# A change to a kernel

A Trainium2 kernel in raw Bass. Each change is traced through the code before it is run; then its result is given, and at the end why.

## The inputs

The reference program's inputs, by name, type and shape:

~~~text
L0_attn_hidden_states: float32 [2, 1024, 256]
L0_attn_Wx: float32 [128, 256]
L0_attn_bx: float32 [128]
L0_attn_Wz: float32 [512, 256]
L0_attn_bz: float32 [512]
L0_attn_conv_w: float32 [512, 1, 4]
L0_attn_conv_b: float32 [512]
L0_attn_WB: float32 [128, 256]
L0_attn_WC: float32 [512, 256]
L0_attn_Wdt_down: float32 [128, 256]
L0_attn_Wdt: float32 [512, 128]
L0_attn_bdt: float32 [512]
L0_attn_A_log: float32 [512, 16]
L0_attn_D: float32 [512]
L0_attn_Wout: float32 [256, 512]
L0_attn_bout: float32 [256]
L0_ffn_gate_kernel: float32 [256, 8]
L0_ffn_w0_kernel: float32 [8, 256, 512]
L0_ffn_w1_kernel: float32 [8, 256, 512]
L0_ffn_wo_kernel: float32 [8, 512, 256]
L0_c: float32 [2, 256]
L0_wmod: float32 [256, 1536]
~~~

## The kernel

This version passes the check below. Parts that the changes do not touch are left out, as marked.

~~~python
from contextlib import ExitStack
import numpy as np
import concourse.bass as bass
from concourse import mybir
F32 = mybir.dt.float32
BF16 = mybir.dt.bfloat16
U32 = mybir.dt.uint32
I32 = mybir.dt.int32
ALU = mybir.AluOpType
ACT = mybir.ActivationFunctionType
AX = mybir.AxisListType
P = 128
NB = 2
L = 1024
DM = 256
DIN = 512
DXB = 128
DS = 16
DC = 4
NE = 8
MLP = 512
T = NB * L
NT = T // P
NTB = L // P
KD = DM // P
CH = DIN // P
HF = 512
BLK = P // DS
GRP = 64
NBK = GRP // BLK
NG = NB * DIN // GRP
# ... lines 32 to 42 stand in the diff
        def sb(name, shape, dt=F32):
            return ctx.enter_context(nc.sbuf_tensor(name, shape, dt))
        def sem(name):
            return ctx.enter_context(nc.semaphore(name))
        xs_dram = nc.dram_tensor("expert_in_scratch", (NS * P, DM), F32, kind="Internal").ap()
        ys_dram = nc.dram_tensor("expert_out_scratch", (NS * P, DM), F32, kind="Internal").ap()
# ... lines 49 to 51 left out
        PS = ctx.enter_context(nc.psum_tensor("PS", [P, 8, HF], F32))
        x_tok = sb("x_tok", [P, NT, DM])
        hT = sb("hT", [P, KD, T])
        uT = sb("uT", [P, NB * CH, L])
        col = sb("col", [P, NCOL])
        bdt2 = sb("bdt2", [P, CH])
# ... lines 58 to 67 stand in the diff
        row = sb("row", [P, DM])
        gate_sb = sb("gate_sb", [P, KD, NE])
        wz_sb = sb("wz_sb", [P, KD, DIN])
        wout_sb = sb("wout_sb", [P, CH, DM])
        w12 = sb("w12", [P, 4, NT])
        posu = sb("posu", [P, 2, NT], U32)
        etab = sb("etab", [P, NS], I32)
        nhalf = sb("nhalf", [P, NT])
        stat = sb("stat", [P, NT, 6])
        mv = sb("mv", [P, NT, 2])
        rstd = sb("rstd", [P, NT])
# ... lines 79 to 81 left out
        def carve(area, size):
            at = [0]
            def take(n, dt=F32):
                words = n if dt is not BF16 else n // 2
                a = area[:, at[0]:at[0] + words]
                at[0] += words
                assert at[0] <= size, at[0]
                return a if dt is F32 else a.bitcast(dt)
            return take
        take = carve(Y, NB * CH * L)
        xn = take(2 * 4 * DM).rearrange("p (r t n) -> p r t n", r=2, t=4)
# ... lines 93 to 100 left out
        take = carve(pool, POOL)
# ... lines 102 to 115 left out
        take = carve(pool, POOL)
# ... lines 117 to 125 left out
        take = carve(pool, POOL)
        w0_sb = take(NE * KD * MLP).rearrange("p (e k n) -> p e k n", e=NE, k=KD)
        w1_sb = take(NE * KD * MLP).rearrange("p (e k n) -> p e k n", e=NE, k=KD)
        v_st = take(2 * DIN).rearrange("p (r k n) -> p r k n", r=2, k=CH)
        x2n = take(2 * DM).rearrange("p (r n) -> p r n", r=2)
        x2m = take(2 * DM).rearrange("p (r n) -> p r n", r=2)
# ... lines 132 to 140 stand in the diff
        tri = take(P, BF16)
        ones = take(P, BF16)
        tots = take(NT * NE).rearrange("p (t n) -> p t n", t=NT)
        pre = take((NT + 1) * NE).rearrange("p (t n) -> p t n", t=NT + 1)
        cnt = take(NE)
        cnti = take(NE, I32)
        off = take(NE + 1)
# ... lines 148 to 151 left out
        ef = take(NS)
        h2row = hT[:, :, :].rearrange("p k n -> p (k n)").rearrange("p (t n) -> p t n", t=NT)
        wo_sb = Y[:, :].rearrange("p (e k n) -> p e k n", e=NE, k=KM)
        take = carve(uT[:, :, :].rearrange("p c n -> p (c n)"), NB * CH * L)
# ... lines 156 to 160 left out
        yo = take(2 * DM).rearrange("p (r n) -> p r n", r=2)
        back_rows = pool[:, 0:2 * NT * DM].rearrange("p (r t n) -> p r t n", r=2, t=NT)
        x_in, small_in, w_in, sels_in = sem("x_in"), sem("small_in"), sem("w_in"), sem("sels_in")
        silu_c, c_wide, mod_mm, mod_step = sem("silu_c"), sem("c_wide"), sem("mod_mm"), sem("mod_step")
        col_done, zero_done, nhalf_done = sem("col_done"), sem("zero_done"), sem("nhalf_done")
        stat_done, aggr_done, rstd_done = sem("stat_done"), sem("aggr_done"), sem("rstd_done")
        xn_done, turned, h_done = sem("xn_done"), sem("turned"), sem("h_done")
        six_mm, six_copied, x_mm, dt_mm = (sem(n) for n in ("six_mm", "six_copied", "x_mm", "dt_mm"))
        xpad_done, u_done, conv_step = sem("xpad_done"), sem("u_done"), sem("conv_step")
        sp_abs, sp_exp, sp_w, sp_ln, sp_k, sp_sub, sp_min = (
            sem(n) for n in ("sp_abs", "sp_exp", "sp_w", "sp_ln", "sp_k", "sp_sub", "sp_min"))
        dt_free, delta_done, du_done = sem("dt_free"), sem("delta_done"), sem("du_done")
        hi_done, r1_done, mid_done, lo_done = (sem(n) for n in ("hi_done", "r1_done", "mid_done", "lo_done"))
        parts_out = [sem(f"parts_out{r}") for r in range(4)]
        B_out, C_out = sem("B_out"), [sem("C_out0"), sem("C_out1")]
        a_over, b_over, c_over, passed = sem("a_over"), sem("b_over"), sem("c_over"), sem("passed")
        sel_done, stk_free = sem("sel_done"), sem("stk_free")
        stk_in, brep_in = [sem("stk_in0"), sem("stk_in1")], [sem("brep_in0"), sem("brep_in1")]
        crep_in = [sem(f"crep_in{h}") for h in range(4)]
# ... lines 180 to 202 stand in the diff
        @block.sync
        def _(sp):
            sp.dma_start(x_tok[:, :, :], x_dram).then_inc(x_in, 16)
            sp.dma_start(cT_sb, cT.rearrange("(k p) n -> p k n", p=P)).then_inc(small_in, 16)
# ... lines 207 to 213 stand in the diff
            for dst, src in ((wdd_sb, wdd), (wx_sb, wx), (wB_sb, wB), (wC_sb, wC), (wz_sb[:, :, :], wz),
                             (wout_sb[:, :, :], wout), (gate_sb[:, :, :], gate)):
                sp.dma_start(dst, src.rearrange("(k p) n -> p k n", p=P)).then_inc(w_in, 16)
# ... lines 217 to 224 stand in the diff
            for r in range(2):
                sp.sem_inc(C_out[r], 16)
            sp.sem_inc(B_out, 16)
            with sp.Fori(0, NB) as b:
                def C_to_dram(c):
                    sp.wait_ge(six_copied, b * SIX + (2 + c + 2))
                    sp.dma_start(C_dram[bass.ds(b * DIN + c * P, P), :], C_st[:, c % 2, :]).then_inc(C_out[c % 2], 16)
                sp.wait_ge(six_copied, b * SIX + 3)
                sp.dma_start(B_dram[bass.ds(b * DXB, P), :], B_st).then_inc(B_out, 16)
# ... lines 234 to 249 left out
            sp.sem_inc(stk_free, 2)
            sp.sem_inc(ysum_done, 2 * NBK)
# ... lines 252 to 269 left out
            for dst, src in ((w0_sb, w0), (w1_sb, w1)):
                for e in range(NE):
                    sp.dma_start(dst[:, e], src[e].rearrange("(k p) n -> p k n", p=P)).then_inc(w01_in, 16)
            sp.wait_ge(c_over, 4)
            for e in range(NE):
                sp.dma_start(wo_sb[:, e], wo[e].rearrange("(k p) n -> p k n", p=P)).then_inc(wo_in, 16)
# ... lines 276 to 298 stand in the diff
            pe.wait_ge(c_wide, KD * NB)
            for j in range(6 * KD):
                for k in range(KD):
                    m = pe.matmul(PS[:, 0, NB * j:NB * j + NB], wmod_sb[:, k, P * j:P * j + P], sc[:, k, :],
# ... lines 303 to 310 left out
            pe.sem_inc(h_done, 4)
# ... lines 312 to 321 left out
            pe.sem_inc(six_copied, 1)
            pe.sem_inc(dt_free, 1)
            pe.sem_inc(xpad_done, 2)
            with pe.Fori(0, NB) as b:
                def project(bank, k_chunks, w, rhs, done):
# ... lines 327 to 329 left out
                    m.then_inc(done, 1)
# ... lines 331 to 361 left out
            pe.sem_inc(sz_done, 2)
# ... lines 363 to 370 left out
            pe.sem_inc(scan_done, 2)
            pe.sem_inc(dbu_done, 2)
            pe.sem_inc(exp_done, 1)
            pe.sem_inc(yev_done, 1)
            def front(g2, r, k):
# ... lines 376 to 389 left out
                if k == NBK - 1:
                    pe.wait_ge(dl_mm, n)
                    pe.sem_inc(stk_free, 1)
# ... lines 393 to 411 left out
            for r in range(2):
                for k in range(NBK):
                    if k + LAG < NBK:
                        front(NG // 2 - 1, r, k + LAG)
                    elif r == 0:
                        front(NG // 2 - 1, 1, k + LAG - NBK)
# ... lines 418 to 438 stand in the diff
            pe.matmul(PS[:, 7, 0:NT * NE], ones, ohs, start=True, stop=True).then_inc(count_mm, 1)
            pe.drain().then_inc(c_over, 1)
            def turn(s2, r):
                pe.wait_ge(xg_in[r], s2 * 16 + 16)
                pe.wait_ge(xT_done, s2 * 2 + (r + 1))
                for k in range(KD):
                    m = pe.transpose(PS[:, 0, P * k:P * k + P], xg[:, r, P * k:P * k + P], ident[:, :])
                m.then_inc(xT_mm, 1)
            def expert_of(s2, r):
                return pe.value_load(etab[0:1, bass.ds(s2 * 2 + r, 1)], min_val=0, max_val=NE - 1)
            def hidden(s2, r):
# ... lines 450 to 460 stand in the diff
                for k in range(KM):
                    m = pe.transpose(PS[:, 1, P * k:P * k + P], inter[:, r, P * k:P * k + P], ident[:, :])
                m.then_inc(iT_mm, 1)
            def outward(s2, r):
                e = expert_of(s2, r)
                pe.wait_ge(iT_done, s2 * 2 + (r + 2))
                pe.wait_ge(yo_done, s2 * 2 + (r + 1))
                for k in range(KM):
                    m = pe.matmul(PS[:, 6 + r, 0:DM], intT[:, r, k, :],
                                  wo_sb[:, bass.ds(e, 1), k, :].rearrange("p e n -> p (e n)"), start=k == 0, stop=k == KM - 1)
                m.then_inc(oe_mm, 1)
            pe.wait_ge(c_over, 4)
            pe.wait_ge(w01_in, 16 * 2 * NE)
            pe.wait_ge(wo_in, 16 * NE)
            pe.sem_inc(xT_done, 1)
            pe.sem_inc(inter_done, 2)
            pe.sem_inc(iT_done, 1)
            pe.sem_inc(yo_done, 2)
# ... lines 479 to 496 stand in the diff
            act.activation(sc, cT_sb, ACT.Silu).then_inc(silu_c, 1)
            for b in range(NB):
                act.activation(negA[:, b, :], col[:, AL:NCOL], ACT.Exp).then_inc(col_done, 1)
            act.wait_ge(mod_step, 3)
            with act.Fori(0, NB) as b:
                for j in range(2):
                    act.wait_ge(turned, b * 2 + (j + 1 + 2))
                    for k in range(KD):
                        act.activation(hT[:, k, bass.ds(b * L + j * HF, HF)], PS[:, 4 + 2 * j + k, :], ACT.Identity,
                                       bias=modc[:, k, bass.ds(b, 1)], scale=modc[:, KD + k, bass.ds(b, 1)]).then_inc(h_done, 1)
            act.wait_ge(zero_done, 2)
            with act.Fori(0, NB) as b:
                def copy_six(use, dst):
                    act.wait_ge(six_mm, b * SIX + (use + 1))
                    act.activation(dst, pair(6), ACT.Copy).then_inc(six_copied, 1)
# ... lines 512 to 521 left out
                def exp_abs(c):
# ... lines 523 to 526 left out
                    act.activation(spa[:, c % 2, :], spa[:, c % 2, :], ACT.Exp, scale=-1.0).then_inc(sp_exp, 1)
# ... lines 528 to 533 left out
                def hi(i):
# ... lines 535 to 542 left out
                    act.activation(parts[:, i % 4, 0, :], src, ACT.Copy).then_inc(hi_done, 1)
                def mid(i):
                    act.wait_ge(r1_done, b * ITEMS + (i + 1 + 3))
                    act.activation(parts[:, i % 4, 1, :], r1[:, i % 2, :], ACT.Copy).then_inc(mid_done, 1)
# ... lines 547 to 596 left out
            act.activation(sel[0:96], sels_f[0:96], ACT.Copy).then_inc(sel_done, 1)
            act.sem_inc(prod_done, 2)
            decay = negA[:, :, :].rearrange("p b n -> p (b n)")
            with act.Fori(0, NG // 2) as g2:
                for n in range(2 * NBK):
                    act.wait_ge(dl_mm, g2 * (2 * NBK) + (n + 1))
                    act.wait_ge(scan_done, g2 * (2 * NBK) + (n + 1))
                    act.activation(da[:, n % 2, :], pair(0), ACT.Exp,
# ... lines 605 to 613 stand in the diff
            act.drain().then_inc(c_over, 1)
            def take_rows(s2, r):
                act.wait_ge(xT_mm, s2 * 2 + (r + 1))
                act.wait_ge(h01_mm, s2 * 2 + (r + 1))
# ... lines 618 to 624 stand in the diff
                act.wait_ge(oe_mm, s2 * 2 + (r + 3))
                act.wait_ge(yo_out[r], s2 * 16 + 16)
                act.activation(yo[:, r, :], PS[:, 6 + r, 0:DM], ACT.Copy).then_inc(yo_done, 1)
            act.wait_ge(c_over, 4)
            act.sem_inc(h01_mm, 2)
            for r in range(2):
                act.sem_inc(yo_out[r], 16)
# ... lines 632 to 646 stand in the diff
            dve.wait_ge(silu_c, 1)
            for k in range(KD):
                for b in range(NB):
                    dve.tensor_scalar(sc_wide[:, k, b, :], ident[:, :], 0.0, sc[:, k, b:b + 1], ALU.mult, ALU.add).then_inc(c_wide, 1)
            dve.memset(zrow[:, :], 0.0).then_inc(zero_rows, 1)
# ... lines 652 to 654 left out
            dve.tensor_scalar(bdt2[:, :], col[:, BDT:BDT + CH], 2.0, None, ALU.mult).then_inc(zero_done, 1)
            dve.wait_ge(col_done, NB)
            dve.tensor_scalar(negA[:, :, :], negA[:, :, :], -1.0, None, ALU.mult).then_inc(col_done, 1)
            dve.wait_ge(x_in, 16)
            with dve.Fori(0, NT) as t:
                dve.bn_stats(stat[:, bass.ds(t, 1), :], x_tok[:, bass.ds(t, 1), :]).then_inc(stat_done, 1)
            dve.wait_ge(stat_done, NT)
            for t in range(NT):
                dve.bn_aggr(mv[:, t, :], stat[:, t, :]).then_inc(aggr_done, 1)
            dve.wait_ge(mod_mm, 1)
            dve.tensor_copy(modc[:, :, :], PS[:, 0, 0:6 * KD * NB].rearrange("p (j b) -> p j b", b=NB)).then_inc(mod_step, 1)
            dve.wait_ge(mod_step, 1)
            for n, j in ((1, KD), (2, 4 * KD)):
                dve.tensor_scalar(modc[:, j:j + KD, :], modc[:, j:j + KD, :], 1.0, None, ALU.add).then_inc(mod_step, 1)
            dve.tensor_copy(grow[:, :, :, :].rearrange("p b i n -> p (b i n)"),
                            PS[:, 1:5, :].rearrange("p a n -> p (a n)")).then_inc(mod_step, 1)
            dve.wait_ge(mod_step, 4)
            gates = grow[:, :, 0:2, :].rearrange("p b i n -> p b (i n)")
            dve.tensor_scalar(grow[:, :, 2, :], grow[:, :, 2, :], 1.0, None, ALU.add).then_inc(mod_step, 1)
            dve.tensor_scalar(gate_tmp[:, 0], gates, 0.0, 2.0, ALU.is_ge, ALU.mult).then_inc(mod_step, 1)
            dve.scalar_tensor_tensor(gate_tmp[:, 1], gates, -1.0, gates, ALU.mult, ALU.max).then_inc(mod_step, 1)
# ... lines 676 to 678 left out
            dve.scalar_tensor_tensor(gates, gate_tmp[:, 0], -1.0, gate_tmp[:, 1], ALU.add, ALU.mult).then_inc(mod_step, 1)
            dve.wait_ge(rstd_done, 2)
            dve.sem_inc(turned, 2)
            with dve.Fori(0, NB) as b:
                for j in range(2):
                    dve.wait_ge(turned, b * 2 + (j + 1))
                    for t in range(4):
                        at = b * NTB + (4 * j + t)
                        dve.tensor_scalar(xn[:, j, t:t + 1, :], x_tok[:, bass.ds(at, 1), :], mv[:, bass.ds(at, 1), 0],
                                          rstd[:, bass.ds(at, 1)], ALU.subtract, ALU.mult).then_inc(xn_done, 1)
            dve.sem_inc(u_done, 2)
            dve.sem_inc(r1_done, 3)
            dve.sem_inc(lo_done, 2)
            with dve.Fori(0, NB) as b:
                def conv(c):
                    dve.wait_ge(xpad_done, b * CH + (c + 3))
                    dve.wait_ge(u_done, b * CH + (c + 1))
                    for k in range(DC):
                        tap = col[:, CW + DC * c + k:CW + DC * c + k + 1]
                        if k == 0:
                            dve.tensor_scalar(acc[:, c % 2, :], xpad[:, c % 2, k:k + L], tap, None, ALU.mult).then_inc(conv_step, 1)
                        else:
                            dve.wait_ge(conv_step, b * (CH * DC) + (c * DC + k))
                            dve.scalar_tensor_tensor(acc[:, c % 2, :], xpad[:, c % 2, k:k + L], tap, acc[:, c % 2, :],
                                                     ALU.mult, ALU.add).then_inc(conv_step, 1)
# ... lines 704 to 717 left out
                def rest(i):
# ... lines 719 to 721 left out
                    dve.tensor_tensor(r1[:, i % 2, :], src[:, i // 2 % 2, :], parts[:, i % 4, 0, :],
                                      ALU.subtract).then_inc(r1_done, 1)
# ... lines 724 to 747 left out
            def drive(g2, r, k):
# ... lines 749 to 753 left out
                dve.tensor_tensor(dbu[:, k % 2, :], pair(2 + 2 * (k % 2)), brep[:, r, :], ALU.mult).then_inc(dbu_done, 1)
            def scan(g2, r, k):
# ... lines 756 to 759 left out
                dve.tensor_tensor_scan(hst[:, k % 2, :], da[:, k % 2, :], dbu[:, k % 2, :], 0.0,
                                       ALU.mult, ALU.add).then_inc(scan_done, 1)
            def leave(g2):
                dve.wait_ge(ysum_done, g2 * (2 * NBK) + 4 * NBK)
                chunk = uT[:, bass.ds(g2, 1), :].rearrange("p c n -> p (c n)")
                dve.scalar_tensor_tensor(chunk, chunk, Dcol[:, bass.ds(g2, 1)], pair(6), ALU.mult, ALU.add).then_inc(yev_done, 1)
# ... lines 766 to 775 left out
            with dve.Fori(1, NG // 2) as g2:
                chunk_of_blocks(g2, False)
            leave(NG // 2 - 1)
            dve.drain().then_inc(b_over, 1)
# ... lines 780 to 844 stand in the diff
            settled()
            step(dve.tensor_tensor(ohs, oh[:, 0].rearrange("p t n -> p (t n)"), oh[:, 1].rearrange("p t n -> p (t n)"), ALU.add))
            assert route[0] == ROUTE["picked"]
            dve.wait_ge(count_mm, 1)
# ... lines 849 to 858 left out
            step(dve.tensor_copy(cnt, cnti))
            step(dve.memset(off[:, 0:1], 0.0))
            for e in range(NE - 1):
                settled()
# ... lines 863 to 873 stand in the diff
            settled()
            for i in range(2):
                step(dve.tensor_tensor(ohp[:, i], oh[:, i], place, ALU.mult))
            settled()
# ... lines 878 to 882 left out
            dve.sem_inc(placed, 1)
            dve.wait_ge(ex_done, 1)
            step(dve.tensor_scalar(w12[:, 2, :], w12[:, 1, :], 1.0, None, ALU.add))
            settled()
            step(dve.reciprocal(w12[:, 2, :], w12[:, 2, :]))
            settled()
            step(dve.tensor_tensor(w12[:, 3, :], w12[:, 1, :], w12[:, 2, :], ALU.mult))
            settled()
# ... lines 891 to 896 stand in the diff
                dve.wait_ge(iT_mm, s2 * 2 + (r + 3))
                dve.wait_ge(oe_mm, s2 * 2 + (r + 1))
                dve.tensor_copy(intT[:, r].rearrange("p k n -> p (k n)"), PS[:, 1, :]).then_inc(iT_done, 1)
            dve.wait_ge(c_over, 4)
# ... lines 901 to 928 stand in the diff
            gp.wait_ge(nhalf_done, 1)
            gp.wait_ge(aggr_done, NT)
            gp.tensor_scalar(rstd[:, :], mv[:, :, 1], EPS, None, ALU.add).then_inc(rstd_done, 1)
            gp.wait_ge(rstd_done, 1)
            gp.tensor_tensor(rstd[:, :], rstd[:, :], nhalf[:, :], ALU.pow).then_inc(rstd_done, 1)
            with gp.Fori(0, NB) as b:
                def corrected(c):
                    gp.wait_ge(sp_k, b * CH + (c + 1))
                    gp.tensor_tensor(spl[:, c % 2, :], spl[:, c % 2, :], spw[:, c % 2, :], ALU.subtract).then_inc(sp_sub, 1)
                def times_u(c):
                    gp.wait_ge(delta_done, b * CH + (c + 1))
                    gp.wait_ge(u_done, b * CH + (c + 3))
                    gp.tensor_tensor(spa[:, c % 2, :], delta[:, c % 2, :],
                                     uT[:, bass.ds(b * CH + c, 1), :].rearrange("p c n -> p (c n)"), ALU.mult).then_inc(du_done, 1)
                def low(i):
                    gp.wait_ge(mid_done, b * ITEMS + (i + 1))
                    gp.tensor_tensor(parts[:, i % 4, 2, :], r1[:, i % 2, :], parts[:, i % 4, 1, :], ALU.subtract).then_inc(lo_done, 1)
# ... lines 946 to 954 left out
            with gp.Fori(0, NG) as g:
                for k in range(NBK):
                    gp.wait_ge(scan_done, g * NBK + (k + 3))
                    if k % 2 == 0:
                        gp.wait_ge(crep_in[k // 2], g * 16 + 16)
                    gp.wait_ge(ysum_done, g * NBK + (k + 1 + 2 * NBK - 4))
# ... lines 961 to 1006 stand in the diff
    from concourse import mybir as _mybir
    from concourse.bass_utils import run_bass_kernel_spmd as _run
    a = {k[3:]: _np.asarray(v) for k, v in inputs.items()}
    at = {k.replace("attn_", ""): v for k, v in a.items()}
# ... lines 1011 to 1016 left out
    cols = _np.concatenate([by_channel(repeated(at["bx"])), by_channel(at["conv_b"]), by_channel(at["bdt"]),
                            by_channel(at["D"]), by_channel(at["bz"]), by_channel(at["conv_w"].reshape(DIN, DC)),
                            at["A_log"].reshape(DIN // BLK, BLK, DS).transpose(2, 1, 0).reshape(P, -1)], axis=1)
    rows = _np.broadcast_to(at["bout"][None], (P, DM))
# ... lines 1021 to 1027 stand in the diff
    m = _np.arange(P)
    for part in range(PARTS):
        for j in range(4):
            sels[32 * part + BLK * j + m % BLK, j, m] = 1
# ... lines 1032 to 1047 left out
~~~

## The check

Each version is built for the chip and then run in the instruction-level simulator with its race detector on. The run must end, and the outputs must be finite and agree with the reference within bounds. A version can fail by a data race, a semaphore race, a deadlock, NaN or inf, wrong values, a read of memory that it has not written, or a refusal by the build. The simulator fills memory that was never written with NaN and refuses most reads of bytes that still belong to an earlier tile. The race detector takes semaphore waits and drains, with what follows from them, as order. Queue order serves between TensorE's matmuls and transposes, except in the row-tile case below; on another engine it does not order a compute instruction's write after an earlier compute instruction's read, whatever the distance. It also counts as data races, when nothing orders them, two engines on one PSUM bank and 32-partition quadrant, reads included; two matmuls from different row tiles of one tiling mode into one bank and quadrant; and two Pool instructions in which different Q7 cores both read or both write the same 16 partitions, the cores being counted from each operand's start partition. A wait on an engine's compute instruction covers its earlier compute instructions. Most reads of SBUF or PSUM bytes last written under another tensor's name are refused, padding included.

## Change 1, to the kernel above

~~~diff
--- before.py
+++ after.py
@@ -32,11 +32,14 @@
 PARTS = 3
 KM = MLP // P
 LAG = 3
-NS = 40
+NS = (2 * T - NE) // P + NE
 EPS = 1e-5
 BX, CB, BDT, DD, BZ, CW, AL = 0, CH, 2 * CH, 3 * CH, 4 * CH, 5 * CH, 5 * CH + CH * DC
 NCOL = AL + DIN // BLK
-CI8, CI40, CYW, CTRI = P, P + NE, P + NE + NS, P + NE + NS + 2 * P - BLK
+CI8, CIS, CYW, CTRI = P, P + NE, P + NE + NS, P + NE + NS + 2 * P - BLK
+SPAIRS = (NS - 3) // 2
+ZS = 3
+assert NS % 2 and NS % ZS == 0
 def adaln_mamba_moe(nc, x, cols, rows, consts, sels, cT, wmod, wx, wz, wB, wC, wdd, wdt, wout, gate, w0, w1, wo, out):
     ctx = ExitStack()
     with ctx:
@@ -58,10 +61,10 @@
         negA = sb("negA", [P, NB, DIN // BLK])
         ident = sb("ident", [P, P])
         iota8 = sb("iota8", [P, NE])
-        iota40 = sb("iota40", [P, NS])
+        iota_s = sb("iota_s", [P, NS])
         tri_f = sb("tri_f", [P, P])
         ywide = sb("ywide", [P, 2 * P - BLK])
-        zrow = sb("zrow", [P, 4 * DM])
+        zrow = sb("zrow", [P, ZS * DM])
         Dcol = sb("Dcol", [P, NB * CH])
         modc = sb("modc", [P, 6 * KD, NB])
         grow = sb("grow", [P, NB, 4, DM])
@@ -132,9 +135,8 @@
         h2s = take(2 * KD * P).rearrange("p (r k n) -> p r k n", r=2, k=KD)
         top8 = take(NT * 8).rearrange("p (t n) -> p t n", t=NT)
         idxf = take(NT * 8).rearrange("p (t n) -> p t n", t=NT)
-        m8 = take(2 * 8).rearrange("p (r n) -> p r n", r=2)
-        i8 = take(2 * 8, U32).rearrange("p (r n) -> p r n", r=2)
-        lgt = take(2 * NE).rearrange("p (r n) -> p r n", r=2)
+        i8 = take(NT * 8, U32).rearrange("p (t n) -> p t n", t=NT)
+        lgt = take(NT * NE).rearrange("p (t n) -> p t n", t=NT)
         oh = take(2 * NT * NE).rearrange("p (r t n) -> p r t n", r=2, t=NT)
         take = carve(Y, NB * CH * L)
         ohs = take(NT * NE, BF16)
@@ -180,23 +182,22 @@
         dl_mm, du_mm, exp_done, dbu_done = sem("dl_mm"), sem("du_mm"), sem("exp_done"), sem("dbu_done")
         scan_done, prod_done, ysum_done, yev_done = sem("scan_done"), sem("prod_done"), sem("ysum_done"), sem("yev_done")
         d_done, zero_rows, xs_zeroed, z_mm, sz_done = (sem(n) for n in ("d_done", "zero_rows", "xs_zeroed", "z_mm", "sz_done"))
-        c_step, o_mm, h2_mm, g_mm, rs_step, h2_done = (
-            sem(n) for n in ("c_step", "o_mm", "h2_mm", "g_mm", "rs_step", "h2_done"))
-        route_step, count_mm, ex_done = sem("route_step"), sem("count_mm"), sem("ex_done")
+        v_done, o_mm, x2_step, aggr2_done, rstd2_done = (
+            sem(n) for n in ("v_done", "o_mm", "x2_step", "aggr2_done", "rstd2_done"))
+        m_step, kept, h2_mm, h2_done, g_mm = (sem(n) for n in ("m_step", "kept", "h2_mm", "h2_done", "g_mm"))
+        route_step, count_mm, ex_done, max_done, index_done = (
+            sem(n) for n in ("route_step", "count_mm", "ex_done", "max_done", "index_done"))
         w01_in, wo_in, sent, xg_in = sem("w01_in"), sem("wo_in"), sem("sent"), [sem("xg_in0"), sem("xg_in1")]
-        xT_mm, xT_done, h01_mm, sil_done, inter_done = (sem(n) for n in ("xT_mm", "xT_done", "h01_mm", "sil_done", "inter_done"))
+        xT_mm, xT_done, h0_mm, h01_mm, sil_done, inter_done = (sem(n) for n in ("xT_mm", "xT_done", "h0_mm", "h01_mm", "sil_done", "inter_done"))
         iT_mm, iT_done, oe_mm, yo_done = (sem(n) for n in ("iT_mm", "iT_done", "oe_mm", "yo_done"))
         yo_out = [sem("yo_out0"), sem("yo_out1")]
         placed, weighed, fin_done, out_done = sem("placed"), sem("weighed"), sem("fin_done"), sem("out_done")
-        got = [sem(f"got{q}") for q in range(4)]
+        got = [sem(f"got{q}") for q in range(NT // 2)]
         ITEMS = 2 * CH
         SIX = 2 + CH
         def pair(bank):
             return PS[:, bank:bank + 2, :].rearrange("p a n -> p (a n)")
-        ROUTE = dict(gap=3, picked=6)
-        STEPS = ("v", "ob", "og", "x2", "st", "ag", "xn", "lg", "mx", "mi", "km", "ki")
-        def stepped(name, j, it):
-            return it * (2 * len(STEPS)) + (2 * STEPS.index(name) + j + 1)
+        ROUTE = dict(gap=5, picked=8)
         x_dram = x.rearrange("(t p) n -> p t n", p=P)
         out_dram = out.rearrange("(t p) n -> p t n", p=P)
         block = ctx.enter_context(nc.Block())
@@ -207,7 +208,7 @@
             sp.dma_start(wmod_sb, wmod.rearrange("(k p) n -> p k n", p=P)).then_inc(small_in, 16)
             sp.dma_start(ident[:, :], consts[:, 0:P]).then_inc(small_in, 16)
             sp.dma_start(iota8[:, :], consts[:, CI8:CI8 + NE]).then_inc(small_in, 16)
-            sp.dma_start(iota40[:, :], consts[:, CI40:CI40 + NS]).then_inc(small_in, 16)
+            sp.dma_start(iota_s[:, :], consts[:, CIS:CIS + NS]).then_inc(small_in, 16)
             sp.dma_start(ywide[:, :], consts[:, CYW:CYW + 2 * P - BLK]).then_inc(small_in, 16)
             sp.dma_start(tri_f[:, :], consts[:, CTRI:CTRI + P]).then_inc(small_in, 16)
             sp.dma_start(col[:, :], cols).then_inc(small_in, 16)
@@ -217,8 +218,8 @@
             sp.dma_start(wdt_sb, wdt).then_inc(w_in, 16)
             sp.dma_start(row[:, :], rows).then_inc(w_in, 16)
             sp.wait_ge(zero_rows, 1)
-            for i in range(NS // 4):
-                sp.dma_start(xs_dram[4 * P * i:4 * P * i + 4 * P, :].rearrange("(n p) c -> p n c", p=P),
+            for i in range(NS // ZS):
+                sp.dma_start(xs_dram[ZS * P * i:ZS * P * i + ZS * P, :].rearrange("(n p) c -> p n c", p=P),
                              zrow[:, :].rearrange("p (n c) -> p n c", c=DM)).then_inc(xs_zeroed, 16)
             for r in range(4):
                 sp.sem_inc(parts_out[r], 64)
@@ -276,23 +277,18 @@
             sp.wait_ge(sent, 16 * 2 * NT)
             def rows_in(slot, r):
                 sp.dma_start(xg[:, r, :], xs_dram[bass.ds(slot * P, P), :]).then_inc(xg_in[r], 16)
-            def rows_out(slot, r):
-                sp.wait_ge(yo_done, slot + 3)
-                sp.dma_start(ys_dram[bass.ds(slot * P, P), :], yo[:, r, :]).then_inc(yo_out[r], 16)
             rows_in(0, 0)
             rows_in(1, 1)
-            with sp.Fori(0, NS // 2 - 1) as s2:
+            with sp.Fori(0, SPAIRS) as s2:
                 for r in range(2):
                     sp.wait_ge(xT_mm, s2 * 2 + (r + 1))
                     rows_in(s2 * 2 + (r + 2), r)
-                for r in range(2):
-                    rows_out(s2 * 2 + r, r)
-            for r in range(2):
-                rows_out(NS - 2 + r, r)
-            with sp.Fori(0, NT // 4) as t4:
-                sp.wait_ge(fin_done, t4 * 4 + 4)
-                sp.dma_start(out_dram[:, bass.ds(t4 * 4, 4), :], x_tok[:, bass.ds(t4 * 4, 4), :]).then_inc(out_done, 16)
-            sp.wait_ge(out_done, 16 * (NT // 4))
+            sp.wait_ge(xT_mm, NS - 2)
+            rows_in(NS - 1, 0)
+            with sp.Fori(0, NT // 2) as t2:
+                sp.wait_ge(fin_done, t2 * 2 + 2)
+                sp.dma_start(out_dram[:, bass.ds(t2 * 2, 2), :], x_tok[:, bass.ds(t2 * 2, 2), :]).then_inc(out_done, 16)
+            sp.wait_ge(out_done, 16 * (NT // 2))
         @block.tensor
         def _(pe):
             pe.wait_ge(silu_c, 1)
@@ -418,21 +414,25 @@
                     back(NG // 2 - 1, r, k)
             pe.drain().then_inc(b_over, 1)
             pe.wait_ge(b_over, 4)
-            with pe.Fori(0, NT // 2) as it:
+            with pe.Fori(0, NT // 2) as t:
                 for j in range(2):
-                    pe.wait_ge(c_step, stepped("v", j, it))
+                    pe.wait_ge(v_done, t * 2 + (j + 1))
                     for k in range(CH):
                         m = pe.matmul(PS[:, j, 0:DM], v_st[:, j, k, :], wout_sb[:, k, :], start=k == 0, stop=k == CH - 1)
                     m.then_inc(o_mm, 1)
+            pe.sem_inc(h2_done, 2)
+            with pe.Fori(0, NT // 2) as t:
                 for j in range(2):
-                    pe.wait_ge(rs_step, it * 10 + (3 * j + 6))
+                    pe.wait_ge(m_step, t * 4 + (2 * j + 2))
+                    pe.wait_ge(h2_done, t * 2 + (j + 1))
                     for k in range(KD):
                         m = pe.transpose(PS[:, 2 + j, P * k:P * k + P], x2m[:, j, P * k:P * k + P], ident[:, :])
                     m.then_inc(h2_mm, 1)
                 for j in range(2):
-                    pe.wait_ge(h2_done, it * 2 + (j + 1))
+                    pe.wait_ge(h2_done, t * 2 + (j + 3))
                     for k in range(KD):
-                        m = pe.matmul(PS[:, 4 + j, 0:NE], h2s[:, j, k, :], gate_sb[:, k, :], start=k == 0, stop=k == KD - 1)
+                        m = pe.matmul(PS[:, 4, bass.ds(t * (2 * NE) + j * NE, NE)], h2s[:, j, k, :], gate_sb[:, k, :],
+                                      start=k == 0, stop=k == KD - 1)
                     m.then_inc(g_mm, 1)
             pe.wait_ge(route_step, ROUTE["picked"])
             pe.matmul(PS[:, 6, 0:NT * NE], tri, ohs, start=True, stop=True)
@@ -450,11 +450,11 @@
                 e = expert_of(s2, r)
                 pe.wait_ge(xT_done, s2 * 2 + (r + 2))
                 pe.wait_ge(inter_done, s2 * 2 + (r + 1))
-                for bank, w in ((2 + 2 * r, w0_sb), (3 + 2 * r, w1_sb)):
+                for bank, w, ready in ((2 + 2 * r, w0_sb, h0_mm), (3 + 2 * r, w1_sb, h01_mm)):
                     for k in range(KD):
                         m = pe.matmul(PS[:, bank, :], xgT[:, r, k, :],
                                       w[:, bass.ds(e, 1), k, :].rearrange("p e n -> p (e n)"), start=k == 0, stop=k == KD - 1)
-                m.then_inc(h01_mm, 1)
+                    m.then_inc(ready, 1)
             def turn_inter(s2, r):
                 pe.wait_ge(inter_done, s2 * 2 + (r + 3))
                 pe.wait_ge(iT_done, s2 * 2 + (r + 1))
@@ -479,18 +479,21 @@
             turn(0, 0)
             turn(0, 1)
             hidden(0, 0)
-            with pe.Fori(0, NS // 2 - 1) as s2:
+            with pe.Fori(0, SPAIRS) as s2:
                 for r in range(2):
                     turn(s2 + 1, r)
                     turn_inter(s2, r)
                     hidden(s2 + r, 1 - r)
                     outward(s2, r)
-            last = NS // 2 - 1
-            turn_inter(last, 0)
-            hidden(last, 1)
-            outward(last, 0)
-            turn_inter(last, 1)
-            outward(last, 1)
+            turn(SPAIRS + 1, 0)
+            turn_inter(SPAIRS, 0)
+            hidden(SPAIRS, 1)
+            outward(SPAIRS, 0)
+            turn_inter(SPAIRS, 1)
+            hidden(SPAIRS + 1, 0)
+            outward(SPAIRS, 1)
+            turn_inter(SPAIRS + 1, 0)
+            outward(SPAIRS + 1, 0)
         @block.scalar
         def _(act):
             act.wait_ge(small_in, 16 * 8)
@@ -605,9 +608,11 @@
                                    scale=decay[:, bass.ds(g2 * (2 * NBK) + n, 1)]).then_inc(exp_done, 1)
             act.drain().then_inc(b_over, 1)
             act.wait_ge(b_over, 4)
-            with act.Fori(0, NT // 2) as it:
+            act.sem_inc(g_mm, 2)
+            with act.Fori(0, NT // 2) as t:
                 for j in range(2):
-                    act.wait_ge(h2_mm, it * 2 + (j + 1))
+                    act.wait_ge(h2_mm, t * 2 + (j + 1))
+                    act.wait_ge(g_mm, t * 2 + (j + 1))
                     act.activation(h2s[:, j], PS[:, 2 + j, 0:DM].rearrange("p (k n) -> p k n", k=KD), ACT.Copy).then_inc(h2_done, 1)
             act.wait_ge(route_step, ROUTE["gap"])
             act.activation(w12[:, 1, :], w12[:, 0, :], ACT.Exp).then_inc(ex_done, 1)
@@ -618,7 +623,7 @@
                 act.activation(xgT[:, r], PS[:, 0, 0:DM].rearrange("p (k n) -> p k n", k=KD),
                                ACT.Copy).then_inc(xT_done, 1)
             def silu_h(s2, r):
-                act.wait_ge(h01_mm, s2 * 2 + (r + 3))
+                act.wait_ge(h0_mm, s2 * 2 + (r + 1))
                 act.wait_ge(inter_done, s2 * 2 + (r + 1))
                 act.activation(sil[:, r, :], PS[:, 2 + 2 * r, :], ACT.Silu).then_inc(sil_done, 1)
             def leave(s2, r):
@@ -632,15 +637,20 @@
             take_rows(0, 0)
             take_rows(0, 1)
             silu_h(0, 0)
-            with act.Fori(0, NS // 2 - 1) as s2:
+            with act.Fori(0, SPAIRS) as s2:
                 for r in range(2):
                     take_rows(s2 + 1, r)
                     silu_h(s2 + r, 1 - r)
                     leave(s2, r)
-            last = NS // 2 - 1
-            silu_h(last, 1)
-            leave(last, 0)
-            leave(last, 1)
+            take_rows(SPAIRS + 1, 0)
+            silu_h(SPAIRS, 1)
+            leave(SPAIRS, 0)
+            silu_h(SPAIRS + 1, 0)
+            leave(SPAIRS, 1)
+            leave(SPAIRS + 1, 0)
+            for t in range(NT):
+                act.wait_ge(got[t // 2], 16 * 4)
+                act.activation(back_rows[:, 1, t, :], back_rows[:, 1, t, :], ACT.Copy, scale=w12[:, 3, t:t + 1]).then_inc(weighed, 1)
         @block.vector
         def _(dve):
             dve.wait_ge(small_in, 16 * 8)
@@ -780,65 +790,73 @@
             dve.wait_ge(b_over, 4)
             y4 = uT[:, :, :].rearrange("p (b c) n -> p b c n", b=NB)
             sz4 = szT.rearrange("p (b c) n -> p b c n", b=NB)
+            dve.sem_inc(o_mm, 2)
+            with dve.Fori(0, NB) as b:
+                def gated(t, j):
+                    def tokens(a):
+                        return a[:, bass.ds(b, 1), :, bass.ds(t * (2 * P) + j * P, P)].rearrange("p b c n -> p (b c) n")
+                    dve.wait_ge(o_mm, b * NTB + t * 2 + (j + 1))
+                    dve.tensor_tensor(v_st[:, j], tokens(y4), tokens(sz4), ALU.mult).then_inc(v_done, 1)
+                def attended(t, j, following):
+                    rows_j = x_tok[:, bass.ds(b * NTB + t * 2 + j, 1), :]
+                    at = b * (4 * NTB) + t * 8 + 4 * j
+                    dve.wait_ge(o_mm, b * NTB + t * 2 + (j + 3))
+                    dve.tensor_tensor(x2n[:, j, :], PS[:, j, 0:DM], row[:, :], ALU.add).then_inc(x2_step, 1)
+                    if following:
+                        gated(t + 1, j)
+                    dve.wait_ge(x2_step, at + 1)
+                    dve.tensor_tensor(x2n[:, j:j + 1, :], x2n[:, j:j + 1, :], grow[:, bass.ds(b, 1), 0, :], ALU.mult).then_inc(x2_step, 1)
+                    dve.wait_ge(x2_step, at + 2)
+                    dve.tensor_tensor(rows_j, rows_j, x2n[:, j:j + 1, :], ALU.add).then_inc(x2_step, 1)
+                    dve.wait_ge(x2_step, at + 3)
+                    dve.sem_inc(passed, 1)
+                    dve.bn_stats(stat[:, bass.ds(b * NTB + t * 2 + j, 1), :], rows_j).then_inc(x2_step, 1)
+                gated(0, 0)
+                gated(0, 1)
+                with dve.Fori(0, NTB // 2 - 1) as t:
+                    attended(t, 0, True)
+                    attended(t, 1, True)
+                attended(NTB // 2 - 1, 0, False)
+                attended(NTB // 2 - 1, 1, False)
+            dve.wait_ge(x2_step, 4 * NT)
+            for t in range(NT):
+                dve.bn_aggr(mv[:, t, :], stat[:, t, :]).then_inc(aggr2_done, 1)
+            dve.wait_ge(rstd2_done, 2)
+            dve.sem_inc(h2_mm, 2)
+            dve.sem_inc(kept, 2)
             with dve.Fori(0, NB) as b:
                 with dve.Fori(0, NTB // 2) as t:
-                    it = b * (NTB // 2) + t
-                    def done(name, j):
-                        dve.wait_ge(c_step, stepped(name, j, it))
-                    def rows_of(j):
-                        return x_tok[:, bass.ds(b * NTB + t * 2 + j, 1), :]
-                    def tokens(a, j):
-                        return a[:, bass.ds(b, 1), :, bass.ds(t * (2 * P) + j * P, P)].rearrange("p b c n -> p (b c) n")
                     for j in range(2):
-                        dve.tensor_tensor(v_st[:, j], tokens(y4, j), tokens(sz4, j), ALU.mult).then_inc(c_step, 1)
-                    for j in range(2):
-                        dve.wait_ge(o_mm, it * 2 + (j + 1))
-                        dve.tensor_tensor(x2n[:, j, :], PS[:, j, 0:DM], row[:, :], ALU.add).then_inc(c_step, 1)
-                    for j in range(2):
-                        done("ob", j)
-                        dve.tensor_tensor(x2n[:, j:j + 1, :], x2n[:, j:j + 1, :], grow[:, bass.ds(b, 1), 0, :], ALU.mult).then_inc(c_step, 1)
-                    for j in range(2):
-                        done("og", j)
-                        dve.tensor_tensor(rows_of(j), rows_of(j), x2n[:, j:j + 1, :], ALU.add).then_inc(c_step, 1)
-                    for j in range(2):
-                        done("x2", j)
-                        dve.sem_inc(passed, 1)
-                        dve.bn_stats(stat[:, j, :], rows_of(j)).then_inc(c_step, 1)
-                    for j in range(2):
-                        done("st", j)
-                        dve.sem_inc(passed, 1)
-                        dve.bn_aggr(mv[:, j, :], stat[:, j, :]).then_inc(c_step, 1)
-                    for j in range(2):
-                        dve.wait_ge(rs_step, it * 10 + (2 * j + 2))
-                        dve.tensor_scalar(x2n[:, j:j + 1, :], rows_of(j), mv[:, j, 0:1], rstd[:, j:j + 1],
-                                          ALU.subtract, ALU.mult).then_inc(c_step, 1)
-                    for j in range(2):
-                        dve.wait_ge(g_mm, it * 2 + (j + 1))
-                        dve.tensor_copy(lgt[:, j, :], PS[:, 4 + j, 0:NE]).then_inc(c_step, 1)
-                    for j in range(2):
-                        done("lg", j)
-                        dve.sem_inc(passed, 1)
-                        dve.max(m8[:, j, :], lgt[:, j, :]).then_inc(c_step, 1)
-                    for j in range(2):
-                        done("mx", j)
-                        dve.sem_inc(passed, 1)
-                        dve.max_index(i8[:, j, :], m8[:, j, :], lgt[:, j, :]).then_inc(c_step, 1)
-                    for j in range(2):
-                        dve.tensor_copy(top8[:, bass.ds(b * NTB + t * 2 + j, 1), :], m8[:, j:j + 1, :]).then_inc(c_step, 1)
-                    for j in range(2):
-                        done("mi", j)
-                        dve.tensor_copy(idxf[:, bass.ds(b * NTB + t * 2 + j, 1), :], i8[:, j:j + 1, :]).then_inc(c_step, 1)
+                        tile = b * NTB + t * 2 + j
+                        row_j = slice(j, j + 1)
+                        dve.scalar_tensor_tensor(x2n[:, row_j, :], x_tok[:, bass.ds(tile, 1), :], mv[:, bass.ds(tile, 1), 0],
+                                                 grow[:, bass.ds(b, 1), 2, :], ALU.subtract, ALU.mult).then_inc(m_step, 1)
+                        dve.wait_ge(m_step, b * (2 * NTB) + t * 4 + (2 * j + 1))
+                        dve.wait_ge(h2_mm, b * NTB + t * 2 + (j + 1))
+                        dve.wait_ge(kept, b * NTB + t * 2 + (j + 1))
+                        dve.scalar_tensor_tensor(x2m[:, row_j, :], x2n[:, row_j, :], rstd[:, bass.ds(tile, 1)],
+                                                 grow[:, bass.ds(b, 1), 3, :], ALU.mult, ALU.add).then_inc(m_step, 1)
             route = [0]
             def step(ins):
                 ins.then_inc(route_step, 1)
                 route[0] += 1
             def settled():
                 dve.wait_ge(route_step, route[0])
-            dve.wait_ge(c_step, stepped("ki", 1, NT // 2 - 1))
+            dve.wait_ge(g_mm, 2 + NT)
+            step(dve.tensor_copy(lgt.rearrange("p t n -> p (t n)"), PS[:, 4, 0:NT * NE]))
             step(dve.tensor_copy(tri, tri_f[:, :]))
             step(dve.memset(ones, 1.0))
+            settled()
+            for t in range(NT):
+                dve.max(top8[:, t, :], lgt[:, t, :]).then_inc(max_done, 1)
+            for t in range(NT):
+                dve.wait_ge(max_done, t + 1)
+                dve.max_index(i8[:, t, :], top8[:, t, :], lgt[:, t, :]).then_inc(index_done, 1)
+            dve.wait_ge(index_done, NT)
+            step(dve.tensor_copy(idxf, i8))
             step(dve.tensor_tensor(w12[:, 0, :], top8[:, :, 1], top8[:, :, 0], ALU.subtract))
             assert route[0] == ROUTE["gap"]
+            settled()
             for i in range(2):
                 step(dve.tensor_tensor(oh[:, i], iota8[:, :].unsqueeze(1).broadcast_to([P, NT, NE]),
                                        idxf[:, :, i:i + 1].broadcast_to([P, NT, NE]), ALU.is_equal))
@@ -863,11 +881,11 @@
                 step(dve.tensor_tensor(off[:, e + 1:e + 2], off[:, e:e + 1], cnt[:, e:e + 1], ALU.add))
             settled()
             step(dve.tensor_scalar(offr, off[:, 0:NE], float(P), None, ALU.mult))
-            step(dve.tensor_scalar(ef, iota40[:, :], off[:, 1:2], None, ALU.is_ge))
+            step(dve.tensor_scalar(ef, iota_s[:, :], off[:, 1:2], None, ALU.is_ge))
             step(dve.tensor_tensor(place, PS[:, 6, 0:NT * NE].rearrange("p (t n) -> p t n", n=NE), pre[:, 0:NT, :], ALU.add))
             for e in range(2, NE):
                 settled()
-                step(dve.scalar_tensor_tensor(ef, iota40[:, :], off[:, e:e + 1], ef, ALU.is_ge, ALU.add))
+                step(dve.scalar_tensor_tensor(ef, iota_s[:, :], off[:, e:e + 1], ef, ALU.is_ge, ALU.add))
             settled()
             step(dve.tensor_copy(etab[:, :], ef))
             step(dve.tensor_tensor(place, place, offr.unsqueeze(1).broadcast_to([P, NT, NE]), ALU.add))
@@ -891,6 +909,7 @@
             dve.drain().then_inc(c_over, 1)
             def gate_h(s2, r):
                 dve.wait_ge(sil_done, s2 * 2 + (r + 1))
+                dve.wait_ge(h01_mm, s2 * 2 + (r + 3))
                 dve.wait_ge(iT_mm, s2 * 2 + (r + 1))
                 dve.tensor_tensor(inter[:, r, :], sil[:, r, :], PS[:, 3 + 2 * r, :], ALU.mult).then_inc(inter_done, 1)
             def take_inter(s2, r):
@@ -901,28 +920,23 @@
             dve.sem_inc(iT_mm, 2)
             dve.sem_inc(oe_mm, 2)
             gate_h(0, 0)
-            with dve.Fori(0, NS // 2 - 1) as s2:
+            with dve.Fori(0, SPAIRS) as s2:
                 for r in range(2):
                     take_inter(s2, r)
                     gate_h(s2 + r, 1 - r)
-            last = NS // 2 - 1
-            take_inter(last, 0)
-            gate_h(last, 1)
-            take_inter(last, 1)
-            for q in range(4):
-                t4 = slice(4 * q, 4 * q + 4)
-                b = q // 2
-                dve.wait_ge(got[q], 16 * 8)
-                step(dve.tensor_tensor(back_rows[:, 0, t4, :], back_rows[:, 0, t4, :],
-                                       w12[:, 2, t4].unsqueeze(2).broadcast_to([P, 4, DM]), ALU.mult))
+            take_inter(SPAIRS, 0)
+            gate_h(SPAIRS, 1)
+            take_inter(SPAIRS, 1)
+            gate_h(SPAIRS + 1, 0)
+            take_inter(SPAIRS + 1, 0)
+            for t in range(NT):
+                mine = back_rows[:, 0, t, :]
+                dve.wait_ge(weighed, t + 1)
+                step(dve.scalar_tensor_tensor(mine, mine, w12[:, 2, t:t + 1], back_rows[:, 1, t, :], ALU.mult, ALU.add))
                 settled()
-                dve.wait_ge(weighed, q + 1)
-                step(dve.tensor_tensor(back_rows[:, 0, t4, :], back_rows[:, 0, t4, :], back_rows[:, 1, t4, :], ALU.add))
+                step(dve.tensor_tensor(mine, mine, grow[:, t // NTB, 1, :], ALU.mult))
                 settled()
-                step(dve.tensor_tensor(back_rows[:, 0, t4, :], back_rows[:, 0, t4, :],
-                                       grow[:, b, 1:2, :].broadcast_to([P, 4, DM]), ALU.mult))
-                settled()
-                dve.tensor_tensor(x_tok[:, t4, :], x_tok[:, t4, :], back_rows[:, 0, t4, :], ALU.add).then_inc(fin_done, 4)
+                dve.tensor_tensor(x_tok[:, t, :], x_tok[:, t, :], mine, ALU.add).then_inc(fin_done, 1)
         @block.gpsimd
         def _(gp):
             gp.memset(nhalf[:, :], -0.5).then_inc(nhalf_done, 1)
@@ -961,46 +975,38 @@
                     gp.tensor_tensor(prod[:, k % 4, :], hst[:, k % 2, :], crep[:, k // 2, :], ALU.mult).then_inc(prod_done, 1)
             gp.drain().then_inc(b_over, 1)
             gp.wait_ge(b_over, 4)
-            with gp.Fori(0, NB) as b:
-                with gp.Fori(0, NTB // 2) as t:
-                    it = b * (NTB // 2) + t
-                    for j in range(2):
-                        gp.wait_ge(c_step, stepped("ag", j, it))
-                        gp.sem_inc(passed, 1)
-                        gp.tensor_scalar(rstd[:, j:j + 1], mv[:, j, 1:2], EPS, None, ALU.add).then_inc(rs_step, 1)
-                        gp.wait_ge(rs_step, it * 10 + (2 * j + 1))
-                        gp.tensor_tensor(rstd[:, j:j + 1], rstd[:, j:j + 1], nhalf[:, 0:1], ALU.pow).then_inc(rs_step, 1)
-                    for j in range(2):
-                        row_j = slice(j, j + 1)
-                        gp.wait_ge(c_step, stepped("xn", j, it))
-                        gp.sem_inc(passed, 1)
-                        gp.tensor_tensor(x2n[:, row_j, :], x2n[:, row_j, :], grow[:, bass.ds(b, 1), 2, :], ALU.mult).then_inc(rs_step, 1)
-                        gp.wait_ge(rs_step, it * 10 + (3 * j + 5))
-                        gp.sem_inc(passed, 1)
-                        gp.tensor_tensor(x2m[:, row_j, :], x2n[:, row_j, :], grow[:, bass.ds(b, 1), 3, :], ALU.add).then_inc(rs_step, 1)
-                        gp.wait_ge(rs_step, it * 10 + (3 * j + 6))
-                        gp.sem_inc(passed, 1)
-                        gp.tensor_copy(h2row[:, bass.ds(b * NTB + t * 2 + j, 1), :], x2m[:, row_j, :]).then_inc(rs_step, 1)
-            gp.wait_ge(rs_step, 10 * (NT // 2))
+            gp.wait_ge(aggr2_done, NT)
+            gp.tensor_scalar(rstd[:, :], mv[:, :, 1], EPS, None, ALU.add).then_inc(rstd2_done, 1)
+            gp.wait_ge(rstd2_done, 1)
+            gp.tensor_tensor(rstd[:, :], rstd[:, :], nhalf[:, :], ALU.pow).then_inc(rstd2_done, 1)
+            with gp.Fori(0, NT // 2) as t:
+                for j in range(2):
+                    gp.wait_ge(m_step, t * 4 + (2 * j + 2))
+                    gp.sem_inc(passed, 1)
+                    gp.tensor_copy(h2row[:, bass.ds(t * 2 + j, 1), :], x2m[:, j:j + 1, :]).then_inc(kept, 1)
+            gp.wait_ge(kept, 2 + NT)
             gp.drain().then_inc(c_over, 1)
             gp.wait_ge(placed, 1)
-            gp.wait_ge(xs_zeroed, 16 * NS // 4)
+            gp.wait_ge(xs_zeroed, 16 * NS // ZS)
             for t in range(NT):
                 for i in range(2):
                     gp.indirect_dma_start(out=xs_dram, out_offset=bass.IndirectOffsetOnAxis(ap=posu[:, i, t:t + 1], axis=0),
                                           in_=h2row[:, t, :], in_offset=None).then_inc(sent, 16)
-            gp.wait_ge(yo_out[0], 16 + 16 * (NS // 2))
+            def rows_out(s2, r):
+                gp.wait_ge(yo_done, s2 * 2 + (r + 3))
+                gp.dma_start(ys_dram[bass.ds(s2 * (2 * P) + r * P, P), :], yo[:, r, :]).then_inc(yo_out[r], 16)
+            with gp.Fori(0, SPAIRS) as s2:
+                for r in range(2):
+                    rows_out(s2, r)
+            for slot in range(2 * SPAIRS, NS):
+                rows_out(slot // 2, slot % 2)
+            gp.wait_ge(yo_out[0], 16 + 16 * (NS // 2 + 1))
             gp.wait_ge(yo_out[1], 16 + 16 * (NS // 2))
             for t in range(NT):
                 for i in range(2):
                     gp.indirect_dma_start(out=back_rows[:, i, t, :], out_offset=None, in_=ys_dram,
                                           in_offset=bass.IndirectOffsetOnAxis(ap=posu[:, i, t:t + 1], axis=0)
-                                          ).then_inc(got[t // 4], 16)
-            for q in range(4):
-                t4 = slice(4 * q, 4 * q + 4)
-                gp.wait_ge(got[q], 16 * 8)
-                gp.tensor_tensor(back_rows[:, 1, t4, :], back_rows[:, 1, t4, :],
-                                 w12[:, 3, t4].unsqueeze(2).broadcast_to([P, 4, DM]), ALU.mult).then_inc(weighed, 1)
+                                          ).then_inc(got[t // 2], 16)
 def kernel(**inputs):
     import numpy as _np
     import concourse.bacc as _bacc
@@ -1021,7 +1027,7 @@
     consts = _np.zeros((P, CTRI + P), _np.float32)
     consts[:, :P] = _np.eye(P)
     consts[:, CI8:CI8 + NE] = _np.arange(NE)
-    consts[:, CI40:CI40 + NS] = _np.arange(NS)
+    consts[:, CIS:CIS + NS] = _np.arange(NS)
     consts[_np.arange(P), CYW + P - BLK + _np.arange(P) % BLK] = 1
     consts[:, CTRI:] = _np.triu(_np.ones((P, P)), 1)
     sels = _np.zeros((32 * PARTS, 4, P), _np.float32)
~~~

### Trace

1. The diff, in order.
- Constants: `NS` is computed, `SPAIRS` and `ZS` are new, `iota40` becomes `iota_s`, and `zrow` shrinks to `ZS * DM`.
- Pool carve: `m8` goes; `i8` and `lgt` grow to NT entries.
- Semaphores: `c_step` and `rs_step` go. `v_done`, `x2_step`, `aggr2_done`, `rstd2_done`, `m_step`, `kept`, `h0_mm`, `max_done` and `index_done` come, and `got` has 8 entries.
- SP: zeroing by threes, row loads for an odd `NS`, output in pairs; `rows_out` leaves.
- PE: the output projection gets its own loop; transposes (banks 2, 3) and gate matmuls (bank 4) get a second one; the expert tail is unrolled.
- ACT: `h2s` copies gain a `g_mm` wait, `silu_h` waits on `h0_mm`, and `back_rows[:, 1]` is scaled here.
- DVE: loops `gated`/`attended`, batched `bn_aggr`, modulation, top-8 after the loop, per-tile finish.
- Pool: one `rstd` pass, `h2row` copies, `rows_out`, gathers.

2. Constants. T = 2048, so NS = 4088 // 128 + 8 = 31 + 8 = 39, odd and divisible by 3; SPAIRS = 18. Zeroing issues 13 DMAs and Pool waits for 16 * 39 // 3 = 208 = 16 * 13. The last block is i = 12, ending at row 39 * 128. The pool carve grows by 112 + 112 - 16 = 208 words, 832 bytes; POOL is on a left-out line, so no total is formed.

3. Is `v_st` or bank j overwritten early? DVE seeds `o_mm` with 2. `gated` for tile n waits for n+1, so the matmul of tile n-2 is done. `attended` waits for n+3, so matmul n is done. PE writes bank j for tile n+2 after `v_done` n+3, and `gated(t + 1, j)` is issued after the PSUM read of tile n, so the wait covers that read. Across b, tile 8 waits for `o_mm` 9, which is seed 2 plus 7 matmuls. Closed.

4. Is `x2n` reused before its read ends? `at` is 4 per tile: tile 0 waits for 1, 2, 3; tile 7 (t=3, j=1) for 29, 30, 31; tile 15 for 61, 62, 63. The wait `at + 3` covers the add that reads `x2n[j]`, ahead of the next write. `bn_aggr` waits for 4 * NT = 64. Pool takes `aggr2_done` 16, raises `rstd2_done` to 1 and waits for it, then to 2; DVE waits for 2. Closed.

5. DVE modulation. `m_step` rises by two per tile, and waits are t*4+1 and t*4+3 for b = 0, with 16 added for b = 1. The write of `x2n[0]` at t+1 follows the wait t*4+3, which covers its reader at t*4+2. The write of `x2n[1]` follows the wait t*4+5, which covers t*4+4. For `x2m[j]`, DVE runs `dve.sem_inc(h2_mm, 2)` and `dve.sem_inc(kept, 2)`, then waits for n+1 of each: tile 0 passes on the seed, tile 2 needs 3, i.e. one transpose and one Pool copy. That side is consistent with a seed of 2.

6. Who else waits on `h2_mm`? ACT: `act.wait_ge(h2_mm, t * 2 + (j + 1))`, then it reads `PS[:, 2 + j, 0:DM]`. Does this allow for the seed? After the seed, k finished transposes give 2 + k. Tile 0 asks for 1 and tile 1 for 2: the seed alone meets both. Tile 2 asks for 3, met by transpose 0 alone; tile 15 asks for 16, met after transpose 13. Reading transpose n requires n+3. The wait is two short on every tile.

7. Does another wait supply the order? ACT also waits for `g_mm` n+1, but its own `act.sem_inc(g_mm, 2)` satisfies that for tiles 0 and 1. For tile 2 it needs gate matmul 0, which PE issues after transposes 0 and 1 and before transpose 2. `b_over` precedes the whole phase. So ACT's read of bank 2 for tile 0 has no edge from transpose 0.

8. Is the transpose ordered after ACT's read instead? PE waits for `h2_done` t*2+(j+1), and `pe.sem_inc(h2_done, 2)` satisfies 1 and 2 for tiles 0 and 1. Its `m_step` wait concerns DVE only, and DVE does not wait for ACT there. Neither direction is ordered: ACT reads bank 2, partitions 0 to 127, while PE may write the same bank and quadrants. The Trainium skill's PSUM page says such a pair on one bank and quadrant must be kept apart by semaphores, for the hardware does not arbitrate.

9. What does the unordered read return? The seed is issued before DVE's first modulation instruction, and transpose 0 needs `m_step` 2, so ACT is free to copy what phase B left in bank 2. These bytes were written under `PS`, so the never-written rule does not clearly apply. Stale `h2s` would then give wrong gate logits, but the access pair is already unordered. Each value that ACT waits for needs the seed, because PE can only increment after the seed through `m_step`; a semaphore race is not evident at this wait.

10. Gate matmuls use bank 4, columns 16t + 8j, up to 128. Each two-matmul group closes before the next opens, so the clearing of written-bits costs nothing. DVE reads after `g_mm` 18, seed 2 plus 16. `lgt`, `top8` and `i8` are each waited for before use. ROUTE: copies and memset are 3, `idxf` 4, gap 5; the picked count of 8 fits two one-hots and `ohs`.

11. Expert tail. SP loads slots 0 to 37, then slot 38 after `xT_mm` 37, so `xg[0]` from slot 36 is free. PE `hidden(19, 0)` waits for `xT_done` 40 = 1 + 39 and `inter_done` 39. `silu_h` reads bank 2+2r after `h0_mm` while PE fills 3+2r, another bank; `gate_h` waits for `h01_mm` n+3 with ACT's seed 2. ACT and DVE tails follow PE's order without a cycle.

12. Exit. `yo_out[0]` needs 16 + 16*20 for 20 even slots, `yo_out[1]` 16 + 16*19. Gathers then overwrite `w0_sb`, whose last reader precedes those stores through `oe_mm`. `got[t // 2]` reaches 64 from four gathers; DVE follows ACT by `weighed`. `w12` is ordered by `c_over`. `fin_done` 2 per pair matches.

13. Weighing. Most counts close, but ACT's `h2_mm` wait does not include DVE's seed of 2. The missing order exists on every schedule and comes before routing and its wrong values. Expected first is a data race on PSUM bank 2 (then 3) between ACT's copy and PE's transpose; wrong values are the second candidate.

Verdict before the run: it fails with a data race (chance of passing: 3 in 100).

### Result

The version failed with a data race.

~~~text
PsumBankConflict: PSUM bank conflict (core 0): PE WRITE(PS) and the earlier Activation READ(PS) both use PSUM bank 2, partitions 0-31, and nothing orders them: the earlier instruction is Activation instruction #233 and engine PE is only synchronized with Activation instructions through #232.
Prior Instruction I-2335 : ACT Activation wait:S[g_mm]>=R[Activation_tmp_2331] out=[dt.float32@pool_set+18432:[[20480, 128], [1, 256]]] in=[dt.float32@PS_set+1024:[[4096, 128], [1, 256]], 0, 1, 0] func=ActivationFunctionType.Copy  update:S[h2_done]++1
Current Instruction I-1308 :  PE Matmult wait:S[h2_done]>=R[PE_tmp_1305] out=[dt.float32@PS_set+1024:[[4096, 128], [1, 128]]] in=[dt.float32@ident_set:[[128, 128], [1, 128]], dt.float32@pool_set+17920:[[20480, 128], [1, 128]]] start_tensor_calc=True stop_tensor_calc=True is_transpose=True tile_size=(128, 128) tile_position=(0, 0) 
~~~

## Trying a fix

Steps 6 to 8 found this. Activation #233 (I-2335) is the `h2s` copy out of bank 2; the PE Matmult I-1308 is the transpose into it, and PE is synchronized only through #232. The `h2_mm` wait must count DVE's seed of 2; the other seeded waits recounted already do.

~~~diff
--- before.py
+++ after.py
@@ -612,5 +612,5 @@
             with act.Fori(0, NT // 2) as t:
                 for j in range(2):
-                    act.wait_ge(h2_mm, t * 2 + (j + 1))
+                    act.wait_ge(h2_mm, t * 2 + (j + 3))
                     act.wait_ge(g_mm, t * 2 + (j + 1))
                     act.activation(h2s[:, j], PS[:, 2 + j, 0:DM].rearrange("p (k n) -> p k n", k=KD), ACT.Copy).then_inc(h2_done, 1)
~~~

Copy n now waits for the seed and n + 1 transposes, so it follows transpose n; transpose n + 2 follows copy n through `h2_done`. The last wait, 18, equals seed 2 plus 16, and PE issues both transposes of a pair before its gate matmuls need a copy, so no cycle arises. The seed precedes PE's increments through `m_step`. The remaining risk is a later fault, in routing, in the expert tail or on left-out lines, that the first one hid. Chance of passing: 87 in 100.

The patched version stopped with an error in the simulator.

~~~text
RuntimeError: Attempt to update semaphore #202 yo_out0 in software dma but it must start at 0 and instead its value is 16
~~~

### A second try, on top of the first

The first cure held as far as this run goes: the bank conflict is gone, and a fault that it hid shows. `yo_out0` holds 16 when a software DMA first updates it. ACT puts it there with `act.sem_inc(yo_out[r], 16)`. Change 1 moved `rows_out` from SP to Pool, whose DMAs use software descriptor generation; the Trainium skill's page "DMA: Bandwidth & Descriptors" requires a DMA's semaphore to be 0 at first use. `yo_out1` has the same seed. The repair must drop both seeds and lower every wait that counts them by 16: `leave` to `s2 * 16`, the final Pool waits to 16 * 20 = 320 and 16 * 19 = 304. This keeps the stores on Pool, as the change intends. The other printed semaphores of Pool DMAs, `sent` and `got`, have no printed seed.

~~~diff
--- before.py
+++ after.py
@@ -629,10 +629,8 @@
             def leave(s2, r):
                 act.wait_ge(oe_mm, s2 * 2 + (r + 3))
-                act.wait_ge(yo_out[r], s2 * 16 + 16)
+                act.wait_ge(yo_out[r], s2 * 16)
                 act.activation(yo[:, r, :], PS[:, 6 + r, 0:DM], ACT.Copy).then_inc(yo_done, 1)
             act.wait_ge(c_over, 4)
             act.sem_inc(h01_mm, 2)
-            for r in range(2):
-                act.sem_inc(yo_out[r], 16)
             take_rows(0, 0)
             take_rows(0, 1)
@@ -1001,6 +999,6 @@
             for slot in range(2 * SPAIRS, NS):
                 rows_out(slot // 2, slot % 2)
-            gp.wait_ge(yo_out[0], 16 + 16 * (NS // 2 + 1))
-            gp.wait_ge(yo_out[1], 16 + 16 * (NS // 2))
+            gp.wait_ge(yo_out[0], 16 * (NS // 2 + 1))
+            gp.wait_ge(yo_out[1], 16 * (NS // 2))
             for t in range(NT):
                 for i in range(2):
~~~

Both semaphores are 0 at Pool's first store. `leave(s2, r)` needs the s2 earlier stores of row r, the same order as before, and passes freely at s2 = 0. Each later store follows the wait through `yo_done`, so its increment cannot race. There are 20 even and 19 odd slots, matching 320 and 304. What remains is the untested stretch after the first store: the stores in Pool's loop, the gathers and the final weighing, whose printed counts close. Chance of passing: 88 in 100.

The patched version passed the check.

The run confirms the seeded `h2_mm` wait together with unseeded `yo_out`; the patched version was not run on a chip. The patch cures both faults: it adds only needed order and gives up no printed overlap or part of the change. The `yo_out` edits (the two seeds, the wait in `leave` and the two final waits) were tested only together. Issuing the stores from SP, as before, would be another place, but it takes back their move to Pool.

## Why change 1 failed

For the first fault, the rule that decides is the check's: two engines on one PSUM bank and 32-partition quadrant need an order. The Trainium skill's PSUM page says that the chip does not arbitrate such accesses and reports an error. Before the change `h2_mm` had no seed, so n+1 meant that transpose n was done. By the code, an early copy also takes stale data into `h2s`, so a chip would be harmed (not run).

The second fault has its own rule: a semaphore that a software DMA updates must start at 0. Before the change SP issued the `yo_out` stores through hardware descriptor generation, and that version passed with ACT's seed of 16. What a chip does with the seed under a Pool store was not run.

The trace in hindsight. Step 6 decided the first fault, with steps 7 and 8 showing that neither `g_mm` nor `h2_done` orders the pair. The first result settles that the bank conflict is met before any wrong value; the stale logits of step 9 remain likely, not run.

The trace missed the second fault. Step 12 sums `yo_out` correctly, 16 + 16 * 20 and 16 + 16 * 19, but accepts the 16 that ACT adds without asking whether the engine that now issues the stores allows it. The change list of step 1 had the needed fact: `rows_out` leaves SP and comes to Pool.

Step 2 left the pool total open because `POOL` is on a left-out line; the runs show that the build accepted it. The pass of the patched version fits the sums of steps 3 to 5 and 10 and the tail of step 11, whose lines it keeps.

To carry over. When a change seeds a semaphore for a new waiter, recount every other wait on that semaphore on all engines, and check whether seeds on the return path leave the first buffers unordered in both directions. When a change puts a DMA on Pool, new or moved, check that its completion semaphore is 0 at first use, and take any seed out of every wait that counts it.
